# Results written to a buffer laid over the split-activation pair, with earlier x prefetch and a single up-front adapter gather

A Trainium2 kernel in raw Bass, reviewed for correctness before it was run.

## The reference

~~~python
import numpy as np
import jax
import jax.numpy as jnp
def _softmax(x, axis=-1):
    return jax.nn.softmax(x, axis=axis)
def _gelu(x):
    return jax.nn.gelu(x, approximate=True)
def _silu(x):
    return jax.nn.silu(x)
def _sigmoid(x):
    return jax.nn.sigmoid(x)
def _layernorm(x, axis=-1, eps=1e-05):
    m = jnp.mean(x, axis=axis, keepdims=True)
    v = jnp.var(x, axis=axis, keepdims=True)
    return (x - m) / jnp.sqrt(v + eps)
def _scatter_add(tgt, idx, src, axis=0):
    return tgt.at[idx].add(src)
def _segment_sum(src, seg, n):
    return jax.ops.segment_sum(src, seg, n)
kernel_name = 'mk_adaln_ffn_d2_seqx_r4_9238da'
def setup_inputs(seed: int=0):
    np.random.seed(seed)
    _w = jnp.asarray
    def _rec_inputs():
        import jax
        import jax.numpy as jnp
        _rk = jax.random.key(seed)
        x = -0.000125 + 0.9999 * jax.random.normal(jax.random.fold_in(_rk, 1), (64, 64, 1024), jnp.float32)
        _lenS = 64 - jax.random.randint(jax.random.fold_in(_rk, 7), (64,), 0, max(1, 64 // 4) + 1, jnp.int32)
        _lenS2 = 64 - jax.random.randint(jax.random.fold_in(_rk, 8), (64,), 0, max(1, 64 // 4) + 1, jnp.int32)
        itok_B_3_7 = jax.random.randint(jax.random.fold_in(_rk, 11), (64,), 3, 8, jnp.int32)
        itok_B_4_50 = jax.random.randint(jax.random.fold_in(_rk, 12), (64,), 4, 51, jnp.int32)
        return (x, itok_B_3_7, itok_B_4_50)
    x, itok_B_3_7, itok_B_4_50 = _rec_inputs()
    def _L0_cond_setup():
        import jax, jax.numpy as jnp
        import numpy as np
        RANK = 16
        ALPHA = 16.0
        SCALING = ALPHA / RANK
        N_ADAPTERS = 8
        IN_F = 1024
        OUT_F = 1024
        BATCH = 4
        SEQ = 512
        key = jax.random.key(seed)
        kx, ka, kb, ki = jax.random.split(key, 4)
        x = jax.random.normal(kx, (BATCH, SEQ, IN_F), dtype=jnp.float32)
        A = jax.random.normal(ka, (N_ADAPTERS, OUT_F, RANK), dtype=jnp.float32) * 0.02
        B = jax.random.normal(kb, (N_ADAPTERS, RANK, IN_F), dtype=jnp.float32) * 0.02
        adapter_ids = jax.random.randint(ki, (BATCH,), 0, N_ADAPTERS, dtype=jnp.int32)
        return {'x': x, 'A': A, 'B': B, 'adapter_ids': adapter_ids}
    _L0_cond_all = _L0_cond_setup()
    _L0_cond_in = {k: v for k, v in _L0_cond_all.items() if k in ('A', 'B')}
    del _L0_cond_all
    def _L0_ffn_setup():
        import jax, jax.numpy as jnp
        import numpy as np
        SCALING = 16.0 / 8.0
        GAMMA = 1.0
        EPS = 1e-12
        key = jax.random.key(seed)
        ks = jax.random.split(key, 8)
        B, T, H, O = (4, 512, 1024, 1024)
        E_tot, E_act, r = (16, 4, 8)
        return {'x': jax.random.normal(ks[0], (B, T, H), jnp.float32), 'W_base': jax.random.normal(ks[1], (O, H), jnp.float32) * 0.02, 'b_base': jax.random.normal(ks[2], (O,), jnp.float32) * 0.02, 'lora_A': jax.random.normal(ks[3], (E_tot, r, H), jnp.float32) * 0.02, 'lora_B': jax.random.normal(ks[4], (E_tot, O, r), jnp.float32) * 0.02, 'router_W': jax.random.normal(ks[5], (E_tot, H), jnp.float32) * 0.02, 'router_b': jax.random.normal(ks[6], (E_tot,), jnp.float32) * 0.02, 'domain_prior': jax.random.uniform(ks[7], (E_tot,), jnp.float32), 'active': jnp.arange(E_act, dtype=jnp.int32)}
    _L0_ffn_all = _L0_ffn_setup()
    _L0_ffn_in = {k: v for k, v in _L0_ffn_all.items() if k in ('W_base', 'b_base', 'lora_A', 'lora_B', 'router_W', 'router_b', 'domain_prior', 'active')}
    del _L0_ffn_all
    def _L1_cond_setup():
        import jax, jax.numpy as jnp
        import numpy as np
        RANK = 16
        ALPHA = 16.0
        SCALING = ALPHA / RANK
        key = jax.random.key(seed)
        k1, k2, k3, k4 = jax.random.split(key, 4)
        batch, n_tok, d_in, d_out, n_adapters, rank = (8, 512, 1024, 1024, 64, RANK)
        x = jax.random.normal(k1, (batch, n_tok, d_in), dtype=jnp.float32)
        A = jax.random.normal(k2, (n_adapters, d_out, rank), dtype=jnp.float32) * 0.02
        B = jax.random.normal(k3, (n_adapters, rank, d_in), dtype=jnp.float32)
        adapter_ids = jax.random.randint(k4, (batch,), 0, n_adapters, dtype=jnp.int32)
        return {'x': x, 'A': A, 'B': B, 'adapter_ids': adapter_ids}
    _L1_cond_all = _L1_cond_setup()
    _L1_cond_in = {k: v for k, v in _L1_cond_all.items() if k in ('A', 'B')}
    del _L1_cond_all
    def _L1_ffn_setup():
        import jax, jax.numpy as jnp
        import numpy as np
        SCALE = 16.0 / 8.0
        key = jax.random.key(seed)
        ks = jax.random.split(key, 6)
        B, S, IN, OUT, E, R = (4, 512, 1024, 1024, 4, 8)
        x = jax.random.normal(ks[0], (B, S, IN), dtype=jnp.float32)
        W = jax.random.normal(ks[1], (OUT, IN), dtype=jnp.float32) * 0.02
        b = jax.random.normal(ks[2], (OUT,), dtype=jnp.float32) * 0.02
        A = jax.random.normal(ks[3], (E, R, IN), dtype=jnp.float32) * 0.02
        Bm = jax.random.normal(ks[4], (E, OUT, R), dtype=jnp.float32) * 0.02
        Wr = jax.random.normal(ks[5], (E, IN), dtype=jnp.float32) * 0.02
        return {'x': x, 'W': W, 'b': b, 'A': A, 'Bm': Bm, 'Wr': Wr}
    _L1_ffn_all = _L1_ffn_setup()
    _L1_ffn_in = {k: v for k, v in _L1_ffn_all.items() if k in ('W', 'b', 'A', 'Bm', 'Wr')}
    del _L1_ffn_all
    return {'x': x, 'itok_B_3_7': itok_B_3_7, 'itok_B_4_50': itok_B_4_50, 'L0_cond_A': _L0_cond_in['A'], 'L0_cond_B': _L0_cond_in['B'], 'L0_ffn_W_base': _L0_ffn_in['W_base'], 'L0_ffn_b_base': _L0_ffn_in['b_base'], 'L0_ffn_lora_A': _L0_ffn_in['lora_A'], 'L0_ffn_lora_B': _L0_ffn_in['lora_B'], 'L0_ffn_router_W': _L0_ffn_in['router_W'], 'L0_ffn_router_b': _L0_ffn_in['router_b'], 'L0_ffn_domain_prior': _L0_ffn_in['domain_prior'], 'L0_ffn_active': _L0_ffn_in['active'], 'L1_cond_A': _L1_cond_in['A'], 'L1_cond_B': _L1_cond_in['B'], 'L1_ffn_W': _L1_ffn_in['W'], 'L1_ffn_b': _L1_ffn_in['b'], 'L1_ffn_A': _L1_ffn_in['A'], 'L1_ffn_Bm': _L1_ffn_in['Bm'], 'L1_ffn_Wr': _L1_ffn_in['Wr']}
def reference(x, itok_B_3_7, itok_B_4_50, L0_cond_A, L0_cond_B, L0_ffn_W_base, L0_ffn_b_base, L0_ffn_lora_A, L0_ffn_lora_B, L0_ffn_router_W, L0_ffn_router_b, L0_ffn_domain_prior, L0_ffn_active, L1_cond_A, L1_cond_B, L1_ffn_W, L1_ffn_b, L1_ffn_A, L1_ffn_Bm, L1_ffn_Wr):
    import jax
    import jax.numpy as jnp
    def _L0_cond_ref(x, A, B, adapter_ids):
        import jax, jax.numpy as jnp
        import numpy as np
        RANK = 16
        ALPHA = 16.0
        SCALING = ALPHA / RANK
        N_ADAPTERS = 8
        IN_F = 1024
        OUT_F = 1024
        BATCH = 4
        SEQ = 512
        B_sel = B[adapter_ids]
        A_sel = A[adapter_ids]
        Bx = jnp.einsum('bni,bri->bnr', x, B_sel)
        out = jnp.einsum('bnr,bor->bno', Bx, A_sel)
        return out * SCALING
    def _L0_ffn_ref(x, W_base, b_base, lora_A, lora_B, router_W, router_b, domain_prior, active):
        import jax, jax.numpy as jnp
        import numpy as np
        SCALING = 16.0 / 8.0
        GAMMA = 1.0
        EPS = 1e-12
        y = jnp.einsum('bth,oh->bto', x, W_base) + b_base
        A = lora_A[active]
        Bm = lora_B[active]
        z = jnp.einsum('bth,erh->bter', x, A)
        contribs = jnp.einsum('bter,eor->bteo', z, Bm) * SCALING
        logits = jnp.einsum('bth,eh->bte', x, router_W) + router_b
        logits = logits[..., active]
        prior = domain_prior[active]
        alpha = jax.nn.softmax(jnp.log(prior + EPS) + logits / GAMMA, axis=-1)
        return y + jnp.einsum('bteo,bte->bto', contribs, alpha)
    def _L1_cond_ref(x, A, B, adapter_ids):
        import jax, jax.numpy as jnp
        import numpy as np
        RANK = 16
        ALPHA = 16.0
        SCALING = ALPHA / RANK
        B_req = B[adapter_ids]
        A_req = A[adapter_ids]
        Bx = jnp.einsum('bni,bri->bnr', x, B_req)
        out = jnp.einsum('bnr,bor->bno', Bx, A_req)
        return out * SCALING
    def _L1_ffn_ref(x, W, b, A, Bm, Wr):
        import jax, jax.numpy as jnp
        import numpy as np
        SCALE = 16.0 / 8.0
        base_out = jnp.einsum('bsi,oi->bso', x, W) + b
        gates = jax.nn.softmax(jnp.einsum('bsi,ei->bse', x, Wr), axis=-1)
        proj_r = jnp.einsum('bsi,eri->bser', x, A)
        lora_out = jnp.einsum('bser,eor->bseo', proj_r, Bm)
        lora_mix = jnp.einsum('bse,bseo->bso', gates * SCALE, lora_out)
        return base_out + lora_mix
    x = x + _L0_ffn_ref(_L0_cond_ref(x, L0_cond_A, L0_cond_B, itok_B_3_7), L0_ffn_W_base, L0_ffn_b_base, L0_ffn_lora_A, L0_ffn_lora_B, L0_ffn_router_W, L0_ffn_router_b, L0_ffn_domain_prior, L0_ffn_active)
    x = x + _L1_ffn_ref(_L1_cond_ref(x, L1_cond_A, L1_cond_B, itok_B_4_50), L1_ffn_W, L1_ffn_b, L1_ffn_A, L1_ffn_Bm, L1_ffn_Wr)
    return x
_drawn_inputs = setup_inputs
def setup_inputs(seed=0):
    import zlib
    import numpy as np
    out = dict(_drawn_inputs(seed))
    spreads = {}
    factors = {'L0_ffn_b_base': 2.814,
     'L0_ffn_lora_A': 8.0,
     'L0_ffn_lora_B': 8.0,
     'L0_ffn_router_W': 8.0,
     'L0_ffn_router_b': 37.037,
     'L0_ffn_domain_prior': 8.0,
     'L1_ffn_b': 5.347}
    for name, (base, spread) in spreads.items():
        noise = np.random.default_rng([zlib.crc32(name.encode()), seed]).standard_normal(out[name].shape)
        drawn = base * np.exp(spread * noise) if base else spread * noise
        out[name] = jnp.asarray(drawn.astype(out[name].dtype))
    for name, factor in factors.items():
        out[name] = (out[name] * factor).astype(out[name].dtype)
    return out
~~~

## The kernel before

This version passed the check below.

Parts that the change does not touch are left out, as marked.

~~~python
from contextlib import ExitStack
import concourse.bass as bass
from concourse import mybir
F32 = mybir.dt.float32
F32R = mybir.dt.float32r
BF16 = mybir.dt.bfloat16
I32 = mybir.dt.int32
ALU = mybir.AluOpType
ACT = mybir.ActivationFunctionType
AX = mybir.AxisListType
P = 128
D = 1024
KT = D // P
SEQS = 64
LEN = 64
RANK = 16
GROUP = 8
STEPS = SEQS // GROUP
TOK = GROUP * LEN
HALF = TOK // 2
HSEQ = GROUP // 2
HR_ = HSEQ * RANK
ADAPT0 = 8
EXP = 4
ER = 8
LR = EXP * ER
FC = EXP * (ER + 1)
HC = P + LR + 2
CH = 4
KC = KT // CH
TT = TOK // P
SLOT = KT * RANK
PACK = KT * (2 * ER + 1) + 2
SLOTS = 2 * CH
SPARE = SLOTS - 1
W1_SLOTS = (4, 5, 6, 7, 4, 5, 6, 4)
POOL_CHUNK = 5
WIDE = D + FC
WIDE_PARTS = ((slice(0, 384), 0), (slice(768, WIDE), 1), (slice(384, 768), 2))
F_PART = 1
F_AT = D - 768
QUARTERS = (2, 3, 0, 1)
EPS = 1e-12
HT = slice(144, 144 + P)
L1ROWS = (slice(0, HR_), slice(HR_, P))
L0ROWS = (slice(HR_, P), slice(0, HR_))
EHIGH = (slice(0, LR), slice(LR, 2 * LR))
ELOW = (slice(2 * LR, 3 * LR), slice(3 * LR, P))
def two_layer_adapter_lora(nc, x_in, id0_row, all_ids, a0, b0_tab, ab1_tab, w0, w1, exp0, exp0_rows,
                           exp1_in, exp1_rows, bias, identity, marks, out):
    with ExitStack() as ctx:
        def sb(name, shape, dt=F32):
            return ctx.enter_context(nc.sbuf_tensor(name, shape, dt))
        def split(name, shape):
            return sb(name + "_hi", shape, F32R), sb(name + "_lo", shape, F32R)
        def sem(name):
            return ctx.enter_context(nc.semaphore(name))
        def bank(name):
            return ctx.enter_context(nc.psum_tensor(name, [P, 512], F32))
        xraw = [sb(f"xraw{i}", [P, KT, TOK]) for i in range(2)]
        slots = [t[:, KC * i:KC * (i + 1), :].rearrange("p k t -> p (k t)") for t in xraw for i in range(CH)]
        xs = split("xs", [P, KT, HALF])
        abraw = sb("abraw", [P, GROUP, 2, SLOT])
        b0raw = sb("b0raw", [P, GROUP, SLOT])
        bst = split("bst", [P, KT, 4, HR_])
        a1s = split("a1s", [P, KT, GROUP * RANK])
        w1s = split("w1s", [P, KT, WIDE])
        ew_hi, ew_lo = split("ew", [P, D])
        hr = sb("hr", [P, KT, 2, HC], F32R)
        res = sb("res", [P, 2, 2, D], F32R)
        k1 = split("k1", [P, TOK])
        cf = [sb(f"cf{i}", [P, 2, TOK], F32R) for i in range(2)]
        ce = sb("ce", [P, TOK], F32R)
        cm = sb("cm", [P, TOK])
        sel = sb("sel", [P, 2, P], F32R)
        misc = sb("misc", [P, 2 * P + (TT + 1) * HR_])
        hsb = misc[:, 0:2 * P].rearrange("p (a n) -> p a n", a=2)
        lp = misc[:, 2 * P:]
        hb = hsb[:, 1, LR:LR + 1]
        hle = sb("hle", [P, 2, P], F32R)
        f0s = sb("f0s", [P, 2, FC], F32R)
        f1s = sb("f1s", [P, 2, 2, FC], F32R)
        lg = sb("lg", [P, TT, EXP])
        mx = sb("mx", [P, TT])
        ex = sb("ex", [P, TT, EXP])
        rs = sb("rs", [P, 2, TT])
        ident = sb("ident", [P, P])
        mark = sb("mark", [P, HALF + P], BF16)
        mask = mark[:, 0:HALF].rearrange("p (a t) -> p a t", a=1).to_broadcast([P, 2, HALF])
        adapter_of = mark[:, HALF:]
        idi = sb("idi", [P, 2, STEPS], I32)
        idf = sb("idf", [P, 2, STEPS])
        ids = sb("ids", [1, 2 * SEQS + EXP], I32)
        cb = sb("cb", [P, 3, EXP])
        bia = sb("bia", [P, 2, KT])
        bsum = sb("bsum", [P, KT])
        hr_hi, hr_lo = hr[:, :, 0, :], hr[:, :, 1, :]
        exp1_hi, exp1_lo = (w[:, :, D:WIDE] for w in w1s)
        m0_tab = nc.dram_tensor("m0_tab", (ADAPT0, RANK, 2, D), F32)
        m0s = (res[:, 0, 0, :], res[:, 0, 1, :])
        zs = misc[:, 0:2 * P][:, 0:TT * FC].rearrange("p (j e c) -> p j e c", j=TT, e=EXP)
        a0raw = b0raw[:].rearrange("p b n -> p (b n)")
        w0raw = slots
        m0f = rows_raw = slots[SPARE]
        w1raw = [slots[i] for i in W1_SLOTS]
        exp0_raw = misc[:, 0:EXP * PACK].rearrange("p (e n) -> p e n", e=EXP)
        exp0_zl = exp0_raw[:, :, 0:KT * (ER + 1)].rearrange("p e (k c) -> p e k c", k=KT)
        exp0_cols = exp0_raw[:, :, KT * (ER + 1):PACK - 2].rearrange("p e (k r) -> p e k r", k=KT)
        exp0_routerb, exp0_prior = exp0_raw[:, :, PACK - 2], exp0_raw[:, :, PACK - 1]
        exp0s = (exp1_hi, exp1_lo)
        exp1_raw = cm[:, 0:KT * FC].rearrange("p (k c) -> p k c", c=FC)
        a0s = a1s
        w0s = w1s
        ps_p, ps_s, ps_z, ps_h, ps_t = (bank(n) for n in ("ps_p", "ps_s", "ps_z", "ps_h", "ps_t"))
        ps_d = [bank(f"ps_d{i}") for i in range(3)]
        ids_in, ident_in, marks_in, exp0_in, exp1_sem, rows_in, a0_in = (
            sem(n) for n in ("ids_in", "ident_in", "marks_in", "exp0_in", "exp1_in", "rows_in", "a0_in"))
        w0_in = [sem(f"w0_in{i}") for i in range(KT)]
        w1_in = [sem(f"w1_in{i}") for i in range(KT)]
        x_in_sem = [sem(f"x_in{i}") for i in range(CH)]
        gathered = sem("gathered")
        stored = [sem(f"stored{i}") for i in range(CH)]
        init_done = sem("init_done")
        a0_hi, a0_lo, small_hi, small_lo, rows_hi, rows_lo = (
            sem(n) for n in ("a0_hi", "a0_lo", "small_hi", "small_lo", "rows_hi", "rows_lo"))
        w0_hi, w0_lo, w1_hi, w1_lo, w1_lo_pool = (
            sem(n) for n in ("w0_hi", "w0_lo", "w1_hi", "w1_lo", "w1_lo_pool"))
        m0_done, m0_hi, m0_copy, m0_lo, m0t_done, m0t_hi, m0t_lo, m0_kept, m0_picked = (
            sem(n) for n in ("m0_done", "m0_hi", "m0_copy", "m0_lo", "m0t_done", "m0t_hi", "m0t_lo", "m0_kept",
                             "m0_picked"))
        bias_step, ln_done = sem("bias_step"), sem("ln_done")
        x_hi, x_lo, x_lo_dve, x_used = (sem(n) for n in ("x_hi", "x_lo", "x_lo_dve", "x_used"))
        b_hi, b_lo, a_hi, a_lo = (sem(n) for n in ("b_hi", "b_lo", "a_hi", "a_lo"))
        cm_done, c0_hi, c0_lo, sel_built, sel_done = (
            sem(n) for n in ("cm_done", "c0_hi", "c0_lo", "sel_built", "sel_done"))
        k1_hi, k1_lo, h_done, h_sum, h_copied, ht_done, ht_hi, ht_lo = (
            sem(n) for n in ("k1_hi", "k1_lo", "h_done", "h_sum", "h_copied", "ht_done", "ht_hi", "ht_lo"))
        m1_done, m1_hi, m1_lo, f1_lo = (sem(n) for n in ("m1_done", "m1_hi", "m1_lo", "f1_lo"))
        z_done, sm_step, exp_done, alpha_done, l_done, t_done, l_hi, l_lo = (
            sem(n) for n in ("z_done", "sm_step", "exp_done", "alpha_done", "l_done", "t_done", "l_hi", "l_lo"))
        z_sum, q_done, qm_done, c1_done, c1_hi, c1_lo = (
            sem(n) for n in ("z_sum", "q_done", "qm_done", "c1_done", "c1_hi", "c1_lo"))
        d_done, d_out = sem("d_done"), sem("d_out")
        block = ctx.enter_context(nc.Block())
        def steps(eng, body, apart=1):
            body(0, 0, False)
            with eng.Fori(0, (STEPS - 1 - apart) // 2) as turn:
                for u in range(2):
                    body(2 * turn + (u + 1), (u + 1) % 2, False)
            for g in range(STEPS - apart, STEPS):
                body(g, g % 2, g == STEPS - 1)
        def b_quarter(tensor, q):
            return tensor[:, :, q, :].rearrange("p k (b r) -> p b k r", b=HSEQ)
        def b_raw(q):
            seqs = slice(0, HSEQ) if q >= 2 else slice(HSEQ, GROUP)
            raw = abraw[:, seqs, 0, :] if q in (1, 2) else b0raw[:, seqs, :]
            return raw.rearrange("p b (k r) -> p b k r", k=KT)
        a_raw = abraw[:, :, 1, :].rearrange("p b (k r) -> p b k r", k=KT)
        def result_banks(last):
            return ps_d + [ps_p, ps_h] if last else ps_d
        def after_step(eng, signal, count):
            if not (isinstance(count, int) and count == 0):
                eng.wait_ge(signal, count)
        @block.sync
        def _(sp):
            def load_x(g, par, i):
                sp.dma_start(xraw[par][:, KC * i:KC * (i + 1), :],
                             x_in[bass.ds(g, 1), :, KC * i:KC * (i + 1), :]
                             .rearrange("a p k t -> p (a k) t")).then_inc(x_in_sem[i], 16)
            def values(first, count, limit):
                return nc.values_load_multi_w_load_instructions(
                    ids[0:1, bass.ds(first, count)], (mybir.EngineType.SP,), min_val=0, max_val=limit - 1)[1]
            def pick(g):
                return tuple(zip(values(g * GROUP, GROUP, ADAPT0), values(g * GROUP + SEQS, GROUP, SEQS)))
            def gather(picks, seqs):
                for b in seqs:
                    n0, n1 = picks[b]
                    sp.dma_start(b0raw[:, b, :],
                                 b0_tab[bass.ds(n0, 1)].rearrange("a p n -> p (a n)")).then_inc(gathered, 16)
                    sp.dma_start(abraw[:, b, :, :].rearrange("p a n -> p (a n)"),
                                 ab1_tab[bass.ds(n1, 1)].rearrange("a p n -> p (a n)")).then_inc(gathered, 16)
            sp.dma_start(ids[:], all_ids).then_inc(ids_in, 16)
            sp.dma_start(a0raw, a0).then_inc(a0_in, 16)
            for k in range(KT):
                sp.dma_start(w0raw[k], w0[k]).then_inc(w0_in[k], 16)
            sp.wait_ge(ids_in, 16)
            experts = values(2 * SEQS, EXP, 16)
            for e, n in enumerate(experts):
                sp.dma_start(exp0_raw[:, e, :], exp0[bass.ds(n, 1)].rearrange("a p n -> p (a n)")
                             ).then_inc(exp0_in, 16)
            picks = pick(0)
            sp.dma_start(ident[:], identity).then_inc(ident_in, 16)
            sp.wait_ge(a0_lo, 1)
            for i in range(CH):
                gather(picks, range(2 * i, 2 * i + 2))
                sp.wait_ge(w0_lo, i + 1)
                load_x(0, 0, i)
            sp.dma_start(mark[:], marks).then_inc(marks_in, 16)
            sp.dma_start(idi[:], id0_row).then_inc(marks_in, 16)
            for k in range(KT):
                if W1_SLOTS[k] in W1_SLOTS[:k]:
                    sp.wait_ge(w1_lo, max(j for j in range(k) if W1_SLOTS[j] == W1_SLOTS[k]) + 1)
                elif W1_SLOTS[k] == SPARE:
                    sp.wait_ge(m0t_done, 1)
                else:
                    sp.wait_ge(w0_lo, W1_SLOTS[k] + 1)
                sp.dma_start(w1raw[k], w1[k]).then_inc(w1_in[k], 16)
                if k == 2:
                    sp.dma_start(exp1_raw.rearrange("p k c -> p (k c)"), exp1_in).then_inc(exp1_sem, 16)
                    sp.dma_start(bia[:], bias).then_inc(exp1_sem, 16)
                    picks = pick(1)
                if k == 3:
                    sp.wait_ge(m0_lo, len(WIDE_PARTS))
                    sp.dma_start(m0_tab[:].rearrange("a r h n -> (a r) h n"), res[:, 0, :, :].bitcast(F32)
                                 ).then_inc(m0_kept, 16)
                if k == 6:
                    sp.wait_ge(w1_lo, 4)
                    for rows0, rows1 in (EHIGH, ELOW):
                        for e, n in enumerate(experts):
                            r0 = rows0.start + e * ER
                            sp.dma_start(rows_raw[r0:r0 + ER, :],
                                         exp0_rows[bass.ds(n, 1)].rearrange("a r o -> (a r) o")
                                         ).then_inc(rows_in, 16)
                        sp.dma_start(rows_raw[rows1, :], exp1_rows).then_inc(rows_in, 16)
            sp.wait_ge(b_lo, 4)
            sp.wait_ge(a_lo, 1)
            gather(picks, range(GROUP))
            sp.wait_ge(w1_lo, KT - 1)
            sp.wait_ge(w1_lo_pool, 1)
            for i in range(CH - 1):
                load_x(1, 1, i)
            sp.wait_ge(rows_lo, 1)
            load_x(1, 1, CH - 1)
            def body(g, par, last):
                ahead = not (isinstance(g, int) and g >= STEPS - 2)
                if ahead:
                    picks = pick(g + 2)
                    sp.wait_ge(a_lo, g + 2)
                    gather(picks, range(HSEQ))
                for i in range(CH):
                    if ahead and i in (1, 2):
                        gather(picks, range(HSEQ + 2 * i - 2, HSEQ + 2 * i))
                    sp.wait_ge(d_out, KT * g + KC * (i + 1))
                    sp.dma_start(out[bass.ds(g, 1), :, KC * i:KC * (i + 1), :]
                                 .rearrange("a p k t -> p (a k) t"),
                                 xraw[par][:, KC * i:KC * (i + 1), :]).then_inc(stored[i], 16)
                    if ahead and i > 0:
                        sp.wait_ge(stored[i - 1], 16 * g + 16)
                        load_x(g + 2, par, i - 1)
                if ahead:
                    sp.wait_ge(stored[CH - 1], 16 * g + 16)
                    load_x(g + 2, par, CH - 1)
            steps(sp, body, 3)
            for i in range(CH):
                sp.wait_ge(stored[i], 16 * STEPS)
        @block.tensor
        def _(pe):
            def product(acc, left, right, first=True, final=True):
                (lh, ll), (rh, rl) = left, right
                pe.matmul(acc, lh, rh, start=first, stop=False, skip_group_check=True)
                pe.matmul(acc, lh, rl, start=False, stop=False, skip_group_check=True)
                return pe.matmul(acc, ll, rh, start=False, stop=final, skip_group_check=True)
            def stacked(acc, high, low, right, first=True, final=True):
                n = right.shape[-1]
                pe.matmul(acc, high, right.rearrange("p a n -> p (a n)"), start=first, stop=False,
                          skip_group_check=True)
                return pe.matmul(acc[:, 0:n], low, right[:, 0, :], start=False, stop=final,
                                 skip_group_check=True)
            def part(pair, *index):
                return tuple(t[index] for t in pair)
            ALL = slice(None)
            def wide_product(n, adapters, weights, k):
                cols, at = WIDE_PARTS[n]
                return product(ps_d[at][:, 0:cols.stop - cols.start], part(adapters, ALL, k, ALL),
                               part(weights, ALL, k, cols), k == 0, k == KT - 1)
            def project(g, half):
                pe.wait_ge(b_lo, 4 * g + 2 * half + 2)
                if half == 0:
                    after_step(pe, cm_done, g)
                for kc in range(CH):
                    if half == 0:
                        pe.wait_ge(x_lo, 6 * g + kc + 1)
                    elif kc % 2 == 0:
                        pe.wait_ge(x_lo, 6 * g + CH + kc // 2 + 1)
                    else:
                        pe.wait_ge(x_lo_dve, 2 * g + kc // 2 + 1)
                    for k in range(KC * kc, KC * (kc + 1)):
                        cols = tuple(t[:, k, 2 - 2 * half:4 - 2 * half, :].rearrange("p a n -> p (a n)")
                                     for t in bst)
                        mm = product(ps_p[:, half * HALF:(half + 1) * HALF], cols, part(xs, ALL, k, ALL),
                                     k == 0, k == KT - 1)
# ... lines 292 to 300 left out
            def turn_m0(k):
                to = ps_s if k < KT // 2 else ps_t
                return pe.transpose(to[:, (k % 4) * P:(k % 4 + 1) * P], m0f[:, k * P:(k + 1) * P], ident[:])
            for k in range(6):
                turn_m0(k)
# ... lines 306 to 318 left out
            def body(g, par, last):
                after_step(pe, h_sum, 2 * g)
                for k in range(KT):
                    high, low = (t[:, k, 1:3, :].rearrange("p a n -> p (a n)") for t in bst)
# ... lines 323 to 326 left out
                pe.wait_ge(c0_lo, g + 1)
                after_step(pe, c1_done, 2 * g)
                for half in range(2):
                    cols = slice(half * HALF, (half + 1) * HALF)
# ... lines 331 to 335 left out
                def wide(n, chunks=range(KT)):
                    for k in chunks:
                        if isinstance(g, int) and g == 0 and n == 0:
                            if k == POOL_CHUNK:
                                pe.wait_ge(w1_lo_pool, 1)
                            else:
                                pe.wait_ge(w1_lo, k + 1 - (k > POOL_CHUNK))
                        mm = wide_product(n, a1s, w1s, k)
# ... lines 344 to 347 left out
                def route(layer, coefs, weights):
                    for j in range(TT):
                        if layer == 1 and j % 2 == 0:
                            pe.wait_ge(c1_lo, 2 * g + j // 2 + 1)
                        high, low = part(coefs, ALL, slice(j * P, (j + 1) * P))
                        mm = stacked(ps_z[:, j * 2 * FC:(j + 1) * 2 * FC], high, low,
                                     weights[:, j // 2, :, :] if layer else weights[:])
                    mm.then_inc(z_done, 1)
                def turn():
# ... lines 357 to 359 left out
                pe.wait_ge(a_lo, g + 1)
                after_step(pe, d_out, KT * g)
                wide(0)
                pe.wait_ge(h_copied, g + 1)
                after_step(pe, l_lo, 2 * g)
                pe.transpose(ps_t[:, 0:P], hsb[:, 0, :], ident[:])
                pe.transpose(ps_t[:, P:2 * P], hsb[:, 1, :], ident[:]).then_inc(ht_done, 1)
                pe.wait_ge(k1_lo, g + 1)
                if isinstance(g, int) and g == 0:
                    pe.wait_ge(m0_lo, len(WIDE_PARTS))
                after_step(pe, l_done, 2 * g)
                route(0, k1, f0s)
                wide(1)
# ... lines 373 to 380 left out
                pe.matmul(ps_s[:], hle[:, 1, :], ce[:], start=False, stop=True, skip_group_check=True
                          ).then_inc(q_done, 1)
                banks = result_banks(last)
                def from_layers(m):
                    pe.wait_ge(m1_lo, 6 * g + (2 if m < 3 else 6))
                    for half in range(2):
                        cols = slice(half * HALF, (half + 1) * HALF)
                        product(banks[m % len(banks)][:, cols],
                                (res[:, half, 0, m * P:(m + 1) * P], res[:, half, 1, m * P:(m + 1) * P]),
                                part(coefs, ALL, cols), half == 0, False)
# ... lines 391 to 393 left out
                            pe.wait_ge(m1_lo, 6 * g + (4, 4, 6)[m])
                        from_layers(m)
                if last:
                    pe.wait_ge(m0_picked, 16 * GROUP * (g + 1))
                else:
                    project(g + 1, 0)
                pe.wait_ge(f1_lo, 2 * g + 2)
                route(1, coefs, f1s)
                pe.wait_ge(m0_picked, 16 * GROUP * (g + 1))
                if last:
                    start_results((0, 1, 3, 4, 2))
                else:
                    project(g + 1, 1)
                pe.wait_ge(l_done, 2 * g + 2)
                turn()
                if not last:
                    start_results(range(3))
                pe.wait_ge(l_lo, 2 * g + 2)
                if isinstance(g, int) and g == 0:
                    pe.wait_ge(rows_lo, 1)
                for m in range(KT):
                    if m >= len(banks):
                        pe.wait_ge(d_out, KT * g + (m + 1 - len(banks)))
                        from_layers(m)
                    for w in (ew_hi, ew_lo):
                        mm = pe.matmul(banks[m % len(banks)][:], w[:, m * P:(m + 1) * P], ce[:], start=False,
                                       stop=w is ew_lo, skip_group_check=True)
                    mm.then_inc(d_done, 1)
            steps(pe, body)
        @block.scalar
        def _(act):
            def copy(dst, src):
                return act.activation(dst, src, ACT.Copy)
            def split_x(g, par, half, chunks=range(CH)):
                n = 2 * g + half
                for i in chunks:
                    act.wait_ge(x_in_sem[i], 16 * g + 16)
                    if not (isinstance(n, int) and n == 0):
                        act.wait_ge(x_used, CH * n + (i + 1 - CH))
                    copy(xs[0][:, KC * i:KC * (i + 1), :],
                         xraw[par][:, KC * i:KC * (i + 1), half * HALF:(half + 1) * HALF]).then_inc(x_hi, 1)
            def split_b(g):
                act.wait_ge(gathered, 16 * 2 * GROUP * (g + 1))
                for q in QUARTERS:
                    copy(b_quarter(bst[0], q), b_raw(q)).then_inc(b_hi, 1)
            def split_a(g):
                act.wait_ge(gathered, 16 * 2 * GROUP * (g + 1))
                copy(a1s[0][:].rearrange("p k (b r) -> p b k r", b=GROUP), a_raw).then_inc(a_hi, 1)
            def h_and_k1(g):
                act.wait_ge(h_sum, 2 * g + 2)
                copy(hsb[:, 1, HR_:HR_ + LR], hsb[:, 1, 0:LR]).then_inc(h_copied, 1)
                act.wait_ge(sel_done, g + 1)
                copy(k1[0][:], ps_s[:]).then_inc(k1_hi, 1)
            def c0_high(g, par):
                act.wait_ge(cm_done, g + 1)
                copy(cf[par][:, 0, :], cm[:]).then_inc(c0_hi, 1)
            act.wait_ge(a0_in, 16)
            copy(a0s[0][:].rearrange("p k n -> p (k n)"), a0raw).then_inc(a0_hi, 1)
            for k in range(KT):
                act.wait_ge(w0_in[k], 16)
                copy(w0s[0][:, k, 0:D], w0raw[k]).then_inc(w0_hi, 1)
            act.wait_ge(exp0_in, 16 * EXP)
            copy(exp0s[0].rearrange("p k (e c) -> p e k c", e=EXP), exp0_zl).then_inc(small_hi, 1)
            copy(hr_hi[:, :, P:P + LR].rearrange("p k (e r) -> p e k r", e=EXP), exp0_cols
                 ).then_inc(small_hi, 1)
            act.wait_ge(bias_step, 1)
            act.activation(cb[:, 1, :], cb[:, 0, :], ACT.Ln).then_inc(ln_done, 1)
            def m0_high(n):
                cols, at = WIDE_PARTS[n]
                width = min(cols.stop, D) - cols.start
                to = slice(cols.start, cols.start + width)
                copy(m0f[:, to], ps_d[at][:, 0:width]).then_inc(m0_copy, 1)
                if n == F_PART:
                    copy(f0s[:, 0, :], ps_d[at][:, F_AT:F_AT + FC])
                copy(m0s[0][:, to], ps_d[at][:, 0:width]).then_inc(m0_hi, 1)
            split_x(0, 0, 0, [0])
            act.wait_ge(m0_done, 1)
            for n in (0, 2):
                m0_high(n)
# ... lines 473 to 504 left out
            def body(g, par, last):
                first = isinstance(g, int) and g == 0
                if not first:
                    h_and_k1(g)
                if not last and not first:
                    split_b(g + 1)
                def wide_high(n):
# ... lines 512 to 530 left out
                for rows in (EHIGH[0], ELOW[0]):
                    copy(hle[rows, 0, :], ps_t[rows, P:2 * P]).then_inc(ht_hi, 1)
                if not last and not first:
                    split_x(g + 1, 1 - par, 0, [0, 1])
                softmax_exp(0)
# ... lines 536 to 554 left out
                if not last:
                    split_x(g + 1, 1 - par, 1, range(1, CH))
                softmax_exp(1)
                if not last:
# ... lines 559 to 564 left out
        def _(dve):
            def low(dst, whole, high):
                return dve.tensor_tensor(dst, whole, high.bitcast(F32), ALU.subtract)
            def masked(g):
                dve.wait_ge(x_used, 2 * CH * (g + 1))
                dve.tensor_tensor(cm[:].rearrange("p (a t) -> p a t", a=2),
                                  ps_p[:].rearrange("p (a t) -> p a t", a=2), mask, ALU.mult).then_inc(cm_done, 1)
            def select(g):
                after_step(dve, sel_done, g)
                for half in range(2):
                    dve.tensor_scalar(sel[:, half, :], adapter_of, idf[:, half, bass.ds(g, 1)], None,
# ... lines 576 to 593 left out
            def split_x_odd(g, par, chunks):
                for i in chunks:
                    dve.wait_ge(x_hi, 2 * CH * g + CH + i + 1)
                    low(xs[1][:, KC * i:KC * (i + 1), :], xraw[par][:, KC * i:KC * (i + 1), HALF:],
                        xs[0][:, KC * i:KC * (i + 1), :]).then_inc(x_lo_dve, 1)
            for t in (hle, f1s, ce):
                dve.memset(t[:].bitcast(F32), 0.0)
# ... lines 601 to 661 left out
            def body(g, par, last):
                first = isinstance(g, int) and g == 0
                if not first:
                    h_to_sbuf(g)
                    k1_low(g)
                if not last and not first:
                    split_b(g + 1)
                def wide_low(n):
# ... lines 670 to 682 left out
                def softmax(layer):
                    at = 9 * g + (4 if layer else 0)
                    dve.wait_ge(z_done, 2 * g + layer + 1)
                    dve.tensor_reduce(zs, ps_z[:, 0:TT * 2 * FC].rearrange("p (j a e c) -> p j e c a", j=TT,
# ... lines 687 to 697 left out
                    dve.tensor_tensor(lg[:], logits,
                                      mx[:].rearrange("p (j a) -> p j a", a=1).to_broadcast([P, TT, EXP]),
                                      ALU.subtract).then_inc(sm_step, 1)
                    if layer == 1 and not last:
                        split_x_odd(g + 1, 1 - par, [3])
                    dve.wait_ge(exp_done, 2 * g + layer + 1)
# ... lines 704 to 717 left out
                wide_low(0)
                dve.wait_ge(ht_hi, 3 * g + 3)
                low(cf[1 - par][:, 1, HT], ps_t[:, 0:P], cf[1 - par][:, 0, HT])
                low(hle[EHIGH[0], 1, :], ps_t[EHIGH[0], P:2 * P], hle[EHIGH[0], 0, :]).then_inc(ht_lo, 1)
                if first:
                    routing_constants()
                softmax(0)
                if first:
                    experts_low()
                wide_low(1)
                coef_low(0)
                if first:
                    split_b(g + 1)
                dve.wait_ge(q_done, g + 1)
                for half in range(2):
                    cols = slice(half * HALF, (half + 1) * HALF)
                    dve.scalar_tensor_tensor(out=ps_s[:, cols], in0=ps_s[:, cols], scalar=hb,
                                             in1=mark[:, 0:HALF], op0=ALU.add, op1=ALU.mult
                                             ).then_inc(qm_done, 1)
                    dve.wait_ge(qm_done, 2 * g + half + 1)
                    dve.tensor_tensor(cm[:, cols], cm[:, cols], ps_s[:, cols], ALU.add).then_inc(c1_done, 1)
                for half in range(2):
                    cols = slice(half * HALF, (half + 1) * HALF)
                    dve.wait_ge(c1_hi, 2 * g + half + 1)
                    low(cf[par][L1ROWS[half], 1, cols], cm[L1ROWS[half], cols], cf[par][L1ROWS[half], 0, cols]
                        ).then_inc(c1_lo, 1)
                if not last:
                    split_x_odd(g + 1, 1 - par, [1])
                if last:
                    wide_low(2)
                softmax(1)
                if not last:
                    wide_low(2)
                coef_low(1)
                if not last:
                    masked(g + 1)
                banks = result_banks(last)
                for m in range(KT):
                    dve.wait_ge(d_done, KT * g + m + 1)
                    dve.scalar_tensor_tensor(out=xraw[par][:, m, :], in0=banks[m % len(banks)][:],
                                             scalar=bsum[:, m:m + 1], in1=xraw[par][:, m, :],
                                             op0=ALU.add, op1=ALU.add).then_inc(d_out, 1)
                    if not last and m == 1:
                        select(g + 1)
                    if not last and m == 2:
                        c0_low(g + 1, 1 - par)
            steps(dve, body)
        @block.gpsimd
        def _(pool):
            def low(dst, whole, high):
                return pool.tensor_tensor(dst, whole, high.bitcast(F32), ALU.subtract)
            def split_x(g, par, half, chunks):
                for i in chunks:
                    pool.wait_ge(x_hi, 2 * CH * g + CH * half + i + 1)
                    low(xs[1][:, KC * i:KC * (i + 1), :],
                        xraw[par][:, KC * i:KC * (i + 1), half * HALF:(half + 1) * HALF],
                        xs[0][:, KC * i:KC * (i + 1), :]).then_inc(x_lo, 1)
            def split_a(g):
                pool.wait_ge(a_hi, g + 1)
                low(a1s[1][:].rearrange("p k (b r) -> p b k r", b=GROUP), a_raw,
                    a1s[0][:].rearrange("p k (b r) -> p b k r", b=GROUP)).then_inc(a_lo, 1)
            def pick_m0(g):
                layer0 = nc.values_load_multi_w_load_instructions(
                    ids[0:1, bass.ds(g * GROUP, GROUP)], (mybir.EngineType.Pool,), min_val=0,
                    max_val=ADAPT0 - 1)[1]
                for b, n0 in enumerate(layer0):
                    half = b // HSEQ
                    r0 = L0ROWS[half].start + (b % HSEQ) * RANK
                    pool.dma_start(res[r0:r0 + RANK, half, :, :],
                                   m0_tab[bass.ds(n0, 1)].rearrange("a r h n -> (a r) h n")).then_inc(m0_picked, 16)
            split_x(0, 0, 0, range(CH))
            split_x(0, 0, 1, (0, 2))
            split_a(0)
            pool.wait_ge(ids_in, 16)
            pool.wait_ge(m0_kept, 16)
            pick_m0(0)
            pool.wait_ge(w1_hi, POOL_CHUNK + 1)
            low(w1s[1][:, POOL_CHUNK, 0:D], w1raw[POOL_CHUNK], w1s[0][:, POOL_CHUNK, 0:D]).then_inc(w1_lo_pool, 1)
            def body(g, par, last):
                if not (isinstance(g, int) and g == 0):
                    pool.wait_ge(d_done, KT * g)
                    pick_m0(g)
                if not last:
                    split_x(g + 1, 1 - par, 0, range(CH))
                    split_x(g + 1, 1 - par, 1, (0, 2))
                    split_a(g + 1)
            steps(pool, body)
def kernel(x, itok_B_3_7, itok_B_4_50, L0_cond_A, L0_cond_B, L0_ffn_W_base, L0_ffn_b_base, L0_ffn_lora_A,
           L0_ffn_lora_B, L0_ffn_router_W, L0_ffn_router_b, L0_ffn_domain_prior, L0_ffn_active, L1_cond_A,
           L1_cond_B, L1_ffn_W, L1_ffn_b, L1_ffn_A, L1_ffn_Bm, L1_ffn_Wr):
    import numpy as np
    import concourse.bacc as bacc
    from concourse.bass_utils import run_bass_kernel_spmd
    x, id0, id1, A0, B0, W0, b0, EA, EB, RW, Rb, prior, active, A1, B1, W1, b1, LA, LB, WR = (
# ... lines 812 to 815 left out
    def tiles(a):
        return np.swapaxes(a.reshape(*a.shape[:-1], KT, P), -1, -2)
    n_exp = EA.shape[0]
    rows = np.arange(P)
# ... lines 820 to 823 left out
    ], axis=1).astype(mybir.dt.np(BF16))
    row_ids = np.repeat(id0.reshape(STEPS, 2, HSEQ).transpose(1, 2, 0), RANK, axis=1)
    none = np.full_like(row_ids[0], -1)
    named = {
        "x_in": x.reshape(STEPS, TOK, KT, P).transpose(0, 3, 2, 1),
        "id0_row": np.stack([np.concatenate([none, row_ids[0]]), np.concatenate([row_ids[1], none])], axis=1),
        "all_ids": np.concatenate([id0, id1, active]).reshape(1, -1),
# ... lines 831 to 850 left out
    for name, a in named.items():
        a = np.ascontiguousarray(a)
        arrays[name] = a
        args.append(nc.dram_tensor(name, a.shape, mybir.dt.from_np(a.dtype), kind="ExternalInput").ap())
    out = nc.dram_tensor("out", (STEPS, P, KT, TOK), F32, kind="ExternalOutput").ap()
    two_layer_adapter_lora(nc, *args, out)
    r = run_bass_kernel_spmd(nc, [arrays], core_ids=[0])
    y = r.results[0]["out"].reshape(STEPS, P, KT, TOK)
    return y.transpose(0, 3, 2, 1).reshape(SEQS, LEN, D)
~~~

## The change

The final add no longer writes its result over `xraw[par]`. It writes into `done`, a 16 KiB per partition view placed on the memory of `xs_hi` and `xs_lo`, which is idle once the next step's projection has consumed it. Each x chunk for step g+2 can therefore be loaded as soon as the residual read is finished, without waiting for the output store to drain. The next split into `xs` waits for the stores that still read those bytes, and all eight adapter gathers are issued together.

~~~diff
--- before.py
+++ after.py
@@ -58,9 +58,11 @@
         def bank(name):
             return ctx.enter_context(nc.psum_tensor(name, [P, 512], F32))
         xraw = [sb(f"xraw{i}", [P, KT, TOK]) for i in range(2)]
         slots = [t[:, KC * i:KC * (i + 1), :].rearrange("p k t -> p (k t)") for t in xraw for i in range(CH)]
+        xs_at = nc.sbuf_base
         xs = split("xs", [P, KT, HALF])
+        done_ = nc.alloc_sbuf_tensor_at("done", [P, KT * TOK], F32, offset=xs_at)
         abraw = sb("abraw", [P, GROUP, 2, SLOT])
         b0raw = sb("b0raw", [P, GROUP, SLOT])
         bst = split("bst", [P, KT, 4, HR_])
         a1s = split("a1s", [P, KT, GROUP * RANK])
@@ -94,8 +96,9 @@
         cb = sb("cb", [P, 3, EXP])
         bia = sb("bia", [P, 2, KT])
         bsum = sb("bsum", [P, KT])
         hr_hi, hr_lo = hr[:, :, 0, :], hr[:, :, 1, :]
+        done = [done_[:, KC * TOK * i:KC * TOK * (i + 1)] for i in range(CH)]
         exp1_hi, exp1_lo = (w[:, :, D:WIDE] for w in w1s)
         m0_tab = nc.dram_tensor("m0_tab", (ADAPT0, RANK, 2, D), F32)
         m0s = (res[:, 0, 0, :], res[:, 0, 1, :])
         zs = misc[:, 0:2 * P][:, 0:TT * FC].rearrange("p (j e c) -> p j e c", j=TT, e=EXP)
@@ -157,8 +160,10 @@
             return raw.rearrange("p b (k r) -> p b k r", k=KT)
         a_raw = abraw[:, :, 1, :].rearrange("p b (k r) -> p b k r", k=KT)
         def result_banks(last):
             return ps_d + [ps_p, ps_h] if last else ps_d
+        def stored_by(g):
+            return 0 if isinstance(g, int) and g == 0 else 16 * g - 16
         def after_step(eng, signal, count):
             if not (isinstance(count, int) and count == 0):
                 eng.wait_ge(signal, count)
         @block.sync
@@ -235,22 +240,15 @@
                 ahead = not (isinstance(g, int) and g >= STEPS - 2)
                 if ahead:
                     picks = pick(g + 2)
                     sp.wait_ge(a_lo, g + 2)
-                    gather(picks, range(HSEQ))
+                    gather(picks, range(GROUP))
                 for i in range(CH):
-                    if ahead and i in (1, 2):
-                        gather(picks, range(HSEQ + 2 * i - 2, HSEQ + 2 * i))
                     sp.wait_ge(d_out, KT * g + KC * (i + 1))
+                    if ahead:
+                        load_x(g + 2, par, i)
                     sp.dma_start(out[bass.ds(g, 1), :, KC * i:KC * (i + 1), :]
-                                 .rearrange("a p k t -> p (a k) t"),
-                                 xraw[par][:, KC * i:KC * (i + 1), :]).then_inc(stored[i], 16)
-                    if ahead and i > 0:
-                        sp.wait_ge(stored[i - 1], 16 * g + 16)
-                        load_x(g + 2, par, i - 1)
-                if ahead:
-                    sp.wait_ge(stored[CH - 1], 16 * g + 16)
-                    load_x(g + 2, par, CH - 1)
+                                 .rearrange("a p k t -> p (a k t)"), done[i]).then_inc(stored[i], 16)
             steps(sp, body, 3)
             for i in range(CH):
                 sp.wait_ge(stored[i], 16 * STEPS)
         @block.tensor
@@ -429,8 +427,10 @@
                 for i in chunks:
                     act.wait_ge(x_in_sem[i], 16 * g + 16)
                     if not (isinstance(n, int) and n == 0):
                         act.wait_ge(x_used, CH * n + (i + 1 - CH))
+                    if half == 0:
+                        after_step(act, stored[i // KC], stored_by(g))
                     copy(xs[0][:, KC * i:KC * (i + 1), :],
                          xraw[par][:, KC * i:KC * (i + 1), half * HALF:(half + 1) * HALF]).then_inc(x_hi, 1)
             def split_b(g):
                 act.wait_ge(gathered, 16 * 2 * GROUP * (g + 1))
@@ -753,9 +753,10 @@
                     masked(g + 1)
                 banks = result_banks(last)
                 for m in range(KT):
                     dve.wait_ge(d_done, KT * g + m + 1)
-                    dve.scalar_tensor_tensor(out=xraw[par][:, m, :], in0=banks[m % len(banks)][:],
+                    dve.scalar_tensor_tensor(out=done[m // KC][:, m % KC * TOK:(m % KC + 1) * TOK],
+                                             in0=banks[m % len(banks)][:],
                                              scalar=bsum[:, m:m + 1], in1=xraw[par][:, m, :],
                                              op0=ALU.add, op1=ALU.add).then_inc(d_out, 1)
                     if not last and m == 1:
                         select(g + 1)
@@ -768,8 +769,10 @@
                 return pool.tensor_tensor(dst, whole, high.bitcast(F32), ALU.subtract)
             def split_x(g, par, half, chunks):
                 for i in chunks:
                     pool.wait_ge(x_hi, 2 * CH * g + CH * half + i + 1)
+                    if half == 0:
+                        after_step(pool, stored[KC + i // KC], stored_by(g))
                     low(xs[1][:, KC * i:KC * (i + 1), :],
                         xraw[par][:, KC * i:KC * (i + 1), half * HALF:(half + 1) * HALF],
                         xs[0][:, KC * i:KC * (i + 1), :]).then_inc(x_lo, 1)
             def split_a(g):
~~~

## The check

The check is the build for the chip, then a run in the instruction-level simulator with its race detector on. The run must end, and the outputs must be finite and agree with the reference within bounds. The ways it can end:

A. it passes
B. a data race: two accesses to the same memory (SBUF, PSUM or DRAM) that nothing orders, a PSUM bank conflict among them
C. a semaphore race: a wait that different increments can meet, or an increment or clear that is not ordered with a wait and can change what the wait sees
D. deadlock or hang: instructions wait on each other for ever, whether the build finds the cycle, the simulator stops, or the run times out
E. NaN or inf turns up in an output or on the way
F. wrong values: finite, but they differ from the reference by more than the check allows
G. a read of memory that was never written or still holds another tile's data, or an access out of bounds
H. the build refuses the kernel: no space, an operand or instruction that the hardware rules do not allow, or a check of the builder such as low-precision accumulation
I. the chip stops the program with an error

## The review, before the run

**Geometry of the overlay.** `xs_hi` and `xs_lo` are each 8·256·4 = 8192 bytes per partition. `done` is 8·512·4 = 16384, so it covers both if `nc.sbuf_base` is the running allocation pointer. `done[0]` and `done[1]` lie on `xs_hi` chunks 0–1 and 2–3, and `done[2]` and `done[3]` on `xs_lo`. ACT's `stored[i // KC]` and Pool's `stored[KC + i // KC]` name the right stores.

**xs reads, then done writes (steps 0–6).** DVE runs `masked(g + 1)` before the result loop. It waits for `x_used` at 8(g+2), so PE has read both halves of xs for g+1. The writes of xs by ACT, Pool and DVE come before those reads. Safe.

**Store of done, then xs overwrite.** `split_x(G)` waits for `stored_by(G)` = 16G−16, which covers stores 0 to G−2. For G = 1 that is 0 and is skipped, correctly. Half 1 follows half 0 through ACT order and `x_used`, and DVE's odd chunks follow through `x_hi`. Safe.

**done(g) written over done(g−1).** DVE has no wait on `stored`. The order is indirect: store(g−1) → `split_x(g+1)` on ACT and Pool → projection of g+1 → `x_used` → DVE. This exists only while there is a step g+1.

At g = 7 there is no `split_x(8)`, no `project(8, ...)` and no `masked(8)`. The largest `stored` wait on ACT or Pool is in `split_x(7)`: 16·7−16 = 96, which covers stores 0–5. Completion of store 6 means 112, and nothing waits for that before SP's closing `sp.wait_ge(stored[i], 16 * STEPS)`.

DVE's last trip waits only for `d_done` at 57 to 64. Those matmuls depend on `m1_lo`, `c1_lo`, `l_lo` and `m0_picked`, none of which descends from store 6. SP does not wait either. So DVE's write of `done[0]` in step 7 and the DMA read of `done[0]` in step 6 are unordered, and likewise the other three chunks.

The old code did not have this conflict, because steps 6 and 7 used different `xraw` buffers. In time the store probably finishes long before, so the values would look right. A detector that follows semaphore order should still report it.

**x loads.** `load_x(g + 2, par, i)` follows `d_out` for its chunk, so the residual read has finished. The earlier split reads lie behind `x_used`. Load g+1 has landed by then, so `x_in_sem[i]` is unambiguous. Safe.

**Gather all at once.** It overwrites sequences 4–7 after `a_lo` ≥ g+2 only. Pool's `split_a(g+1)` follows its half-1 split. That split needs ACT work placed after the step's layer-1 coefficient copies, which need `c1_done`. DVE produces `c1_done` after all of `split_b(g+1)`, step 0 included. The ACT lines are partly hidden, but this looks ordered.

**Deadlock.** `split_x(g+1)` waits for store g−1. SP issued that store in its previous body, before waiting for `a_lo` ≥ g+2. No cycle.

**Shapes and build.** The store's DRAM side and `done[i]` are both [128, 1024]. Element order and count agree. `alloc_sbuf_tensor_at` and `sbuf_base` are new here, and a strict builder could refuse this.

**Semaphore counts.** Stores 6 and 7 can share `stored[i]` in flight, but the final wait of 128 needs every increment. Safe.

**Numerics and initial values.** The add is the same, and all of `done[i]` is written before its store.

Least trusted: the last trip's writes to `done[m // KC]`, which have no wait for the step-6 stores. A DVE wait on `stored` at 16·7 in the last step would close it.

A 13%, B 65%, C 2%, D 2%, E 1%, F 2%, G 2%, H 12%, I 1%

Forecast: B

## The result

The version failed with a data race.

~~~text
RaceCondition: Single-core race (core 0)
WRITE(done_49) without proper synchronization with prior op READ(done_49) that updates stored0 to 112, but this WRITE only waited on stored0 >= 96. The prior op is SDMA packets on HWDGE queue of SP (qSPDynamicHW) engines 0,1,2,3,4,5,6,7,8,9,10,11,12,13,14,15 (#222 on engine 0).
Prior Instruction I-1723 :  SP DMACopy wait:S[d_out]>=50 out=[dt.float32@out_set+3145728:[[4096, 128], [1, 1024]]] in=[dt.float32@done_49_set:[[4096, 128], [1, 1024]]] queue=qSPDynamicHW mode=Copy oob_is_err=True cce_op=AluOpType.bypass single_packet=False ant_dge_precooked=True  update:S[stored0]+=16
Current Instruction I-4145 : DVE TensorScalarPtr wait:S[d_done]>=57 out=[dt.float32@done_49_set:[[4096, 128], [1, 512]]] in=[dt.float32@ps_d0_set:[[512, 128], [1, 512]], dt.float32@bsum_set:[[8, 128], [1, 1]], dt.float32@xraw1_set:[[4096, 128], [1, 512]]] op0=AluOpType.add reverse0=False op1=AluOpType.add reverse1=False apply_transpose=False is_tensor_scalar_addr=False is_scalar_tensor_tensor=True is_tensor_tensor_scan=False negate_second_output=False  update:S[d_out]++1
~~~

## The repair

A later version passed the same check. Against the failing version:

~~~diff
--- before.py
+++ after.py
@@ -747,18 +747,20 @@
                     wide_low(2)
                 softmax(1)
                 if not last:
                     wide_low(2)
                 coef_low(1)
                 if not last:
                     masked(g + 1)
                 banks = result_banks(last)
                 for m in range(KT):
+                    if last and m % KC == 0:
+                        dve.wait_ge(stored[m // KC], 16 * g)
                     dve.wait_ge(d_done, KT * g + m + 1)
                     dve.scalar_tensor_tensor(out=done[m // KC][:, m % KC * TOK:(m % KC + 1) * TOK],
                                              in0=banks[m % len(banks)][:],
                                              scalar=bsum[:, m:m + 1], in1=xraw[par][:, m, :],
                                              op0=ALU.add, op1=ALU.add).then_inc(d_out, 1)
                     if not last and m == 1:
                         select(g + 1)
                     if not last and m == 2:
                         c0_low(g + 1, 1 - par)
~~~

## Why

The change moves the output of the final add from `xraw[par]` to `done`, one 16 KiB per partition buffer used by every step. Under that name two kinds of operation touch it each step. DVE writes it with `out=done[m // KC][:, m % KC * TOK:(m % KC + 1) * TOK]`, and SP's DMA reads it with `done[i]).then_inc(stored[i], 16)`. DVE must not write step g's results until the step g−1 store has finished reading.

Each write in the DVE result loop has a wait for `d_done` and none for `stored`. The wait for the store is borrowed from the next step's x split:

- In `split_x(g+1)`, ACT and Pool wait for `stored` to reach `stored_by(g+1)` = 16(g+1) − 16 = 16g, which is the completion of store g−1.
- PE projects step g+1 from `xs`, and `masked(g + 1)` on DVE waits for `x_used` at `2 * CH * (g + 2)`.
- The DVE result loop comes after `masked(g + 1)`.

For g = 1 to 6 this chain orders store g−1 before the new writes. At g = 7, `last` is true. The body then skips `masked(g + 1)`, and no `split_x(8)` exists. The strongest wait DVE inherits is the one from `split_x(7)`, 16·7 − 16 = 96, which covers stores 0 to 5. Store 6 raises each counter to 112.

The message agrees number for number. The prior op waits for `S[d_out]>=50`, and 8·6 + 2·(0 + 1) = 50 is g = 6, i = 0. Its output offset 3145728 is 6 · 128 · 8 · 512. The current op waits for `S[d_done]>=57`, and 8·7 + 0 + 1 = 57 is g = 7, m = 0; it reads `xraw1`, and 7 is odd. "that updates stored0 to 112, but this WRITE only waited on stored0 >= 96" is the gap just derived.

The version before had no such conflict. Step 6 stored from `xraw[0]` and step 7 wrote `xraw[1]`. The `stored` waits dropped from SP are not the cause: they stood under `if ahead`, so they ended at g = 5 and reached 96 at most.

The repair adds two lines: `if last and m % KC == 0:` and `dve.wait_ge(stored[m // KC], 16 * g)`. At g = 7, m = 0, 2, 4 and 6 wait for `stored[0]` to `stored[3]` at 112, each just before the first write to its chunk.

This cures the fault. A full count means the store has landed, so its source has been read. Step 7's own store of chunk i cannot help to fill the count, because SP issues it after `d_out` at 58 + 2i, which follows the wait. The wait does not deadlock: store 6 waits for `d_out` values from 50 to 56, all raised in step 6, and SP's earlier waits need nothing from step 7. Earlier steps get no new wait and need none. The repaired version passed.

The repair leaves the overlay, the `stored_by` waits, the earlier `load_x` and the single `gather(picks, range(GROUP))` as they were, so none of them needed a change to pass.

The report names only the first conflict, on `stored0`. That the other three chunks raced too follows from the same code but was not reported. Whether the values of the failing version would have been right is not settled.

## On a chip

The ordering is absent on a chip as well: the Trainium skill's page "DMA: Bandwidth & Descriptors" gives the completion semaphore as what tells that a transfer's data has landed, and DVE does not wait for it here. If store 6 were still reading when step 7 writes, part of step 7's results could go out in step 6's place. By the code, nearly a whole step lies between that store's issue and the overwrite, so harm looks unlikely in ordinary timing, but no run on a chip is shown.

## The review in hindsight

The review was right, and the deciding step was to ask which wait orders `done(g)` over `done(g−1)`. It found that the order was borrowed: "This exists only while there is a step g+1." It then put numbers on the last trip, 96 held against 112 needed, and these are the two values in the tool's message. The fix it proposed, a DVE wait on `stored` at 16·7 in the last step, is the repair.

The 12% for H rested on the new allocation call. The message shows the store built, with both sides as `[1, 1024]` rows, so that refusal did not come about. Its remark that "the values would look right" remains untested.

## What to carry to other kernels

When a change turns per-parity buffers into one shared buffer, write down for each overwrite which wait covers the previous reader, an outgoing DMA included. If that wait is inherited from preparing the next step, trace the last trip by itself: where the preparation is skipped, the ordering goes with it. Compare the largest count reached by any wait that the last overwrite is ordered after with the count that the last store before that overwrite produces; here 96 against 112 showed the race before any run.
